# A change to a kernel

A Trainium2 kernel in raw Bass. Each change is traced through the code before it is run; then its result is given, and at the end why.

## The inputs

From the reference program:

~~~python
kernel_name = 'mk_adj_resnorm_d2_adj_r2_01cb90'
~~~

The reference program's inputs, by name, type and shape:

~~~text
x: float32 [128, 128, 128]
adj: float32 [128, 128]
L0_gnn_W1: float32 [256, 128]
L0_gnn_b1: float32 [256]
L0_gnn_g1: float32 [256]
L0_gnn_be1: float32 [256]
L0_gnn_W2: float32 [128, 256]
L0_gnn_b2: float32 [128]
L0_gnn_g2: float32 [128]
L0_gnn_be2: float32 [128]
L1_gnn_Wg0: float32 [128, 128]
L1_gnn_bg0: float32 [128]
L1_gnn_Wg1: float32 [128, 128]
L1_gnn_bg1: float32 [128]
L1_gnn_Wih: float32 [4, 512, 128]
L1_gnn_Whh: float32 [4, 512, 128]
L1_gnn_bih: float32 [4, 512]
L1_gnn_bhh: float32 [4, 512]
~~~

## The kernel

This version passes the check below. Parts that the changes do not touch are left out, as marked.

~~~python
from contextlib import ExitStack
from dataclasses import dataclass
import numpy as np
import concourse.bass as bass
from concourse import mybir
ALU = mybir.AluOpType
ACT = mybir.ActivationFunctionType
AX_X = mybir.AxisListType.X
F32 = mybir.dt.float32
F16 = mybir.dt.float16
P = 128
BANK = 512
CB = BANK // P
GB = 2 * CB
EPS = 1e-5
W_SCALE = 16.0
I, F, G, O = range(4)
T_TILE = 16
@dataclass(frozen=True)
class Unit:
# ... lines 21 to 27 left out
    def last(self):
# ... lines 29 to 33 left out
    def cols(self):
        return BANK if self.p == 1 else self.windows * P
# ... lines 36 to 116 left out
assert TURN_ORDER == ADD_ORDER
def moment_rows(piece):
    return range(0, 3) if piece[1] == 0 else range(3, 4)
def moment_of(tile, r):
    return MOMENT_ORDER.index((tile, 0 if r < 3 else 3))
def resnorm_gnn_kernel(nc, x, adj, W1, b1, g1, be1, W2, b2, g2, be2,
                       Wg0, bg0, Wg1, bg1, Wih, Whh, bih, bhh, out):
    B = x.shape[0]
    H1 = W1.shape[0] // P
    CHUNKS = B // CB
    GROUPS = B // GB
    GCOLS = GB * P
    PERIODS = Wih.shape[0]
    NG = 4 * PERIODS
    TILES = P // T_TILE
    assert x.shape[1:] == (P, P) and H1 == 2 and B == P and GROUPS == 16 and PERIODS == 4
    x_rows = x.rearrange("b n d -> n b d")
    x1_dram = nc.dram_tensor("x1_scratch", [B, P, P], F32, kind="Internal").ap()
    x1_rows = x1_dram.rearrange("b n d -> n b d")
    with ExitStack() as ctx:
        def sb(name, shape, dt=F32):
            return ctx.enter_context(nc.sbuf_tensor(name, shape, dt))
        def sem(name):
            return ctx.enter_context(nc.semaphore(name))
        ident = sb("ident", [P, P])
        ident16 = sb("ident16", [P, P], F16)
        ones = sb("ones", [P, P])
        minus_half = sb("minus_half", [P, 16])
        adj_n = sb("adj_n", [P, P])
        a_norm = sb("a_norm", [P, P])
        tmp_pp = sb("tmp_pp", [P, P])
        adjT = sb("adjT", [P, P])
        ahatT = sb("ahatT", [P, P])
        w1T = sb("w1T", [P, H1, P])
        w2T = sb("w2T", [P, H1, P])
        wg0_sb = sb("wg0_sb", [P, P])
        wg1_sb = sb("wg1_sb", [P, P])
# ... lines 154 to 159 stand in the diff
        bias_tb = sb("bias_tb", [P, P, CB], F16)
        wih = sb("wih", [P, 2, NG * P], F16)
        whh = sb("whh", [P, 2, (NG - 4) * P], F16)
        st1 = sb("st1", [P, H1, CHUNKS, 6])
        st2 = sb("st2", [P, CHUNKS, 6])
        mean_var = sb("mean_var", [P, 3, 2])
        bn_scale = sb("bn_scale", [P, 3])
        bn_shift = sb("bn_shift", [P, 3])
        bn_rstd = sb("bn_rstd", [P, 3])
        store = sb("store", [P, H1, B * P])
        hist = store[:, 1, :].bitcast(F16).rearrange("p (s t b) -> p s t b", s=2, b=B)
        slots = store[:, 0, :].rearrange("p (k n) -> p k n", n=GCOLS)
        ring = sb("ring", [P, 6, GCOLS])
        x_in = ring[:, 0:2, :].rearrange("p k (j n) -> p (k j) n", n=BANK)
        aggT = ring[:, 2, :].rearrange("p (k n) -> p k n", n=BANK)
        relu1 = ring[:, 4:6, :].rearrange("p q (h n) -> p q h n", h=H1)
        res = [ring[:, k, :].rearrange("p (b n) -> p b n", b=GB) for k in range(4)]
        h0T, u1 = (ring[:, k, :].rearrange("p (b n) -> p b n", b=GB) for k in (4, 5))
        x1_tile = [half.rearrange("p k (t n) -> p (k t) n", n=P) for half in
                   [ring[:, 2 * k:2 * k + 2, :] for k in range(3)] + [slots[:, 10 + 2 * k:12 + 2 * k, :] for k in range(3)]]
        X1_RING = len(x1_tile)
        def z_slot(g):
            return slots[:, g, :].rearrange("p (b n) -> p b n", b=GB)
        def gnn16(g):
            return slots[:, g, :].bitcast(F16).rearrange("p (s h n) -> p s h n", s=2, h=2)
        last_gnn16 = slots[:, GROUPS - 2:GROUPS, :].bitcast(F16).rearrange("p g (s h n) -> p g s h n", s=2, h=2)
        CELLS = {2: 3, 3: 3, 4: 4}
        cell_bufs, hid_bufs = {}, {}
        for n, (p, k) in enumerate((p, k) for p, count in CELLS.items() for k in range(count)):
            cell_bufs[p, k] = slots[:, n // 2, n % 2 * BANK:(n % 2 + 1) * BANK]
            hid_bufs[p, k] = slots[:, 5 + n // 2, n % 2 * BANK:(n % 2 + 1) * BANK].bitcast(F16)\
                .rearrange("p (s n) -> p s n", s=2)
        work = sb("work", [P, 10, BANK])
        acts = work[:, 0:8, :].rearrange("p (k g) n -> p k g n", k=2)
        tanh_c = work[:, 8:10, :]
        blocks = work[:, :, :].rearrange("p k (j n) -> p (k j) n", n=P)
        lstm_rows = blocks[:, 0:2 * NG - 4, :]
        w12_rows = blocks[:, 28:32, :]
        vec_rows = blocks[:, 32, :]
        bg_rows = blocks[:, 33:35, :]
        assert 2 * NG - 4 <= 28
# ... lines 201 to 206 stand in the diff
        end_mv = sb("end_mv", [P, 4, 5, 4 * CB])
        ps = ctx.enter_context(nc.psum_tensor("ps", [P, 8, BANK], F32))
        U0, Z, H0, U1, GNN = (3, 4), (5, 6), (7, 3), (4, 5), (6, 7)
        TURN = 6
        ld_adj, ld_w12, ld_wg, ld_vec, ld_bg, ld_lstm = (
            sem(f"ld_{n}") for n in ("adj", "w12", "wg", "vec", "bg", "lstm"))
        consts_done, prep_pe, prep_dve, dinv_done = (
            sem(n) for n in ("consts_done", "prep_pe", "prep_dve", "dinv_done"))
        w_turned, w_hi_done, w_lo_done = sem("w_turned"), sem("w_hi_done"), sem("w_lo_done")
        x_loaded = [sem(f"x_loaded{k}") for k in range(4)]
        agg_summed, agg_copied = sem("agg_summed"), sem("agg_copied")
        chan_summed, chan_stored, chan_stats = sem("chan_summed"), sem("chan_stored"), sem("chan_stats")
        bn_moments, bn_rstd_done, bn_step, bn_ready = (
            sem("bn_moments"), sem("bn_rstd_done"), sem("bn_step"), sem("bn_ready"))
        relu_done, out_summed, out_stored, out_stats = (
            sem("relu_done"), sem("out_summed"), sem("out_stored"), sem("out_stats"))
        res_loaded = [sem(f"res_loaded{k}") for k in range(4)]
        x1_spilled = [sem(f"x1_spilled{k}") for k in range(4)]
        z_ready, z_turned, y_ready, y_stats, ln_var, ln_step, ln_rstd, x1_ready = (
            sem(n) for n in ("z_ready", "z_turned", "y_ready", "y_stats", "ln_var", "ln_step", "ln_rstd",
                             "x1_ready"))
        u0_summed, u0_copied = sem("u0_summed"), sem("u0_copied")
        h0_summed, h0_copied = sem("h0_summed"), sem("h0_copied")
# ... lines 230 to 239 left out
        def split_weights(job):
            if job < PERIODS:
                return wih[:, :, job * BANK:(job + 1) * BANK]
            return whh[:, :, (job - PERIODS) * BANK:(job - PERIODS + 1) * BANK]
# ... lines 244 to 246 left out
        def chunks_by_four(eng, body):
            for c in range(4):
                body(c, c)
            with eng.Fori(1, CHUNKS // 4) as k:
                for q in range(4):
                    body(k * 4 + q, q)
        def columns(buffer, u):
            if u.blocked:
                return buffer[:, 0:BANK].rearrange("k (q t b) -> k t q b", q=4, b=CB)
            if u.p == 1:
                return buffer[:, 0:BANK].rearrange("k (t b) -> k t b", b=CB)
            return buffer[:, 0:u.cols].rearrange("k (w b) -> k w b", b=B)
        def gate_columns(buffer, u):
            if u.blocked:
                return buffer[:, 0:BANK].rearrange("k (g h n) -> k g h n", g=2, h=2)
# ... lines 262 to 264 left out
                n0 = (u.tile - N_GROUPED) * P
                return last_gnn16[:, :, part, :, n0:n0 + P]
            if u.p == 1:
                return gnn16(u.tile // 2)[:, part, u.tile % 2, :].rearrange("k (t b) -> k t b", b=CB)
            return hist[:, part, u.times(), :]
        def unit_output(u, part):
            if u.blocked:
                t0 = 32 * (u.tile - N_GROUPED)
                return hist[:, part, t0:t0 + 32, B - 4 * CB:B].rearrange("k t (q b) -> k t q b", b=CB)
            if u.p == 1:
                return hist[:, part, :, u.tile * CB:(u.tile + 1) * CB]
            if u.last:
                return hist[:, part, u.times(), :]
            return columns(hid_bufs[u.p, u.tile % CELLS[u.p]][:, part, :], u)
        def unit_cell(n):
            u = UNITS[n]
            if u.p == 1:
                return acts[:, n % 2, G, :]
            return cell_bufs[u.p, u.tile % CELLS[u.p]][:, 0:u.cols]
        block = ctx.enter_context(nc.Block())
        @block.sync
        def _(sp):
            sp.dma_start(adj_n[:], adj).then_inc(ld_adj, 16)
# ... lines 288 to 294 stand in the diff
                load_x(c, c)
            sp.wait_ge(consts_done, 1)
            for row, v in ((VB1, b1), (VG1, g1), (VBE1, be1), (VB2, b2), (VG2, g2), (VBE2, be2)):
                sp.dma_start(vec_rows[row:row + v.shape[0] // P, :],
                             v.rearrange("(r p) -> r p", p=P)).then_inc(ld_vec, 16)
            for row, v in ((VIH, bih), (VHH, bhh)):
                sp.dma_start(vec_rows[row:row + NG, :],
                             v.rearrange("a (r p) -> (a r) p", p=P)).then_inc(ld_vec, 16)
            for k, v in enumerate((bg0, bg1)):
                sp.dma_start(bg_rows[:, k, :], v.rearrange("(a n) -> a n", a=1).broadcast_to([P, P]))\
                    .then_inc(ld_bg, 16)
            sp.dma_start(wg0_sb[:], Wg0).then_inc(ld_wg, 16)
            sp.dma_start(wg1_sb[:], Wg1).then_inc(ld_wg, 16)
# ... lines 308 to 316 stand in the diff
                sp.wait_ge(x1_ready, pieces_through(g))
                sp.dma_start(x1_rows[:, g * GB:(g + 1) * GB, :], res[g % 4]).then_inc(x1_spilled[g % 4], 16)
            sp.wait_ge(chan_summed, H1 * CHUNKS)
            for g in range(4):
                load_residual(g)
            for g in range(GROUPS):
                spill(g)
                if 2 <= g < GROUPS - 2:
                    sp.wait_ge(x1_spilled[(g - 2) % 4], 16 * ((g - 2) // 4 + 1))
                    sp.wait_ge(u0_summed, 2 * (g - 1))
                    load_residual(g + 2)
            def load_x1(tile):
                sp.dma_start(x1_tile[tile % X1_RING], x1_dram[:, tile * T_TILE:(tile + 1) * T_TILE, :])\
                    .then_inc(x1_loaded[tile % X1_RING], 16)
            for k in range(4):
                sp.wait_ge(x1_spilled[k], 16 * (GROUPS // 4))
            sp.wait_ge(gnn_summed, 2 * GROUPS)
            sp.wait_ge(gate_done, GATE0[N_EARLY])
            for tile in range(X1_RING):
                load_x1(tile)
            for n, (tile, r) in enumerate(SCALING_ORDER):
                if r < 2:
                    continue
                sp.wait_ge(end_scaled, n + 1)
                rows = slice(0, 3) if r == 2 else slice(3, 4)
                sp.dma_start(
# ... lines 343 to 346 left out
                if r == 3 and tile + X1_RING < TILES:
                    sp.wait_ge(out_written[tile % X1_RING], 32 * (tile // X1_RING + 1))
                    load_x1(tile + X1_RING)
            for k in range(X1_RING):
                sp.wait_ge(out_written[k], 32 * len(range(k, TILES, X1_RING)))
        @block.gpsimd
        def _(pool):
            nc.gpsimd.memset(vec_rows, 0.0).then_inc(consts_done, 1)
            nc.gpsimd.memset(ident[:], 0.0).then_inc(consts_done, 1)
            nc.gpsimd.memset(ident16[:], 0.0).then_inc(consts_done, 1)
            nc.gpsimd.memset(ones[:], 1.0).then_inc(consts_done, 1)
            nc.gpsimd.memset(minus_half[:], -0.5).then_inc(consts_done, 1)
            nc.gpsimd.memset(small[:], 0.0).then_inc(consts_done, 1)
            pool.wait_ge(consts_done, 6)
            for m in (ident, ident16):
                nc.gpsimd.affine_select(out=m[:], in_=m[:], compare_op=ALU.not_equal, fill=1.0, base=0,
                                        pattern=[[-1, P]], channel_multiplier=1).then_inc(consts_done, 1)
            pool.wait_ge(prep_dve, DEG_STEP)
            nc.gpsimd.tensor_tensor(small[:, 4:5], small[:, 3:4], minus_half[:, 0:1], ALU.pow)\
                .then_inc(dinv_done, 1)
            for n, cols in enumerate((slice(0, H1), slice(H1, H1 + 1))):
                pool.wait_ge(bn_moments, H1 if n == 0 else H1 + 1)
                width = cols.stop - cols.start
                nc.gpsimd.tensor_scalar(bn_rstd[:, cols], mean_var[:, cols, 1], EPS, 1.0, ALU.add, ALU.mult)\
# ... lines 371 to 374 left out
            for n, (g, b0, b1) in enumerate(LN_PIECES):
                mv = ln_mv[:, g % 2, :, :]
                pool.wait_ge(ln_var, n + 1)
                nc.gpsimd.tensor_tensor(mv[:, 4, b0:b1], mv[:, 3, b0:b1], minus_half[:, 0:b1 - b0], ALU.pow)\
                    .then_inc(ln_rstd, 1)
                if g == 0:
                    continue
                pool.wait_ge(ln_step, 4 * (n + 1))
                pool.wait_ge(ln_rstd, n + 1)
                if g == 1:
                    pool.wait_ge(x1_ready, n)
                for b in range(GB):
                    row = res[g % 4][:, b, :]
                    last = nc.gpsimd.tensor_scalar(row, row, mv[:, 1, b:b + 1], mv[:, 4, b:b + 1],
                                                   ALU.subtract, ALU.mult)
                last.then_inc(x1_ready, 1)
            for n, piece in enumerate(MOMENT_ORDER):
                rows = moment_rows(piece)
                cols = slice(rows.start * CB, rows.stop * CB)
                pool.wait_ge(end_var, n + 1)
                nc.gpsimd.tensor_tensor(end_mv[:, piece[0] % 4, 4, cols], end_mv[:, piece[0] % 4, 3, cols],
                                        minus_half[:, 0:CB * len(rows)], ALU.pow).then_inc(end_rstd, 1)
        @block.tensor
        def _(pe):
            pe.wait_ge(consts_done, N_CONSTS)
            pe.wait_ge(ld_adj, 16)
# ... lines 401 to 448 stand in the diff
                for h in range(H1):
                    last = nc.tensor.matmul(ps[:, q % 2, :], w2T[:, h, :], relu1[:, q % 2, h, :],
                                            start=(h == 0), stop=(h == H1 - 1))
                last.then_inc(out_summed, 1)
            chunks_by_four(pe, second_layer)
            def lstm_unit(n):
                u = UNITS[n]
                for v in sources(u):
                    pe.wait_ge(lo_done, NUMBER[v] + 1)
                if u.p == 1:
                    pe.wait_ge(gnn_lo_done, 2 * GROUPS if u.blocked else u.tile + 1)
                for j, gate in enumerate(u.gates):
                    q = GATE0[n] + j
                    wait(pe, gate_done, gate_before(q) + 1)
                    acc = gate_columns(ps[:, gate_bank(q), :], u)
                    col = (4 * (u.p - 1) + gate) * P
                    w_hi, w_lo = wih[:, 0, col:col + P], wih[:, 1, col:col + P]
                    x_hi, x_lo = unit_input(u, 0), unit_input(u, 1)
                    nc.tensor.matmul(acc, w_hi, x_hi, start=True, stop=False)
                    nc.tensor.matmul(acc, w_hi, x_lo, start=False, stop=False)
                    last = nc.tensor.matmul(acc, w_lo, x_hi, start=False, stop=u.first)
                    if not u.first:
                        before = Unit(u.p, u.tile, u.s - 1)
# ... lines 472 to 480 left out
                        last = nc.tensor.matmul(acc, w_hi, h_lo, start=False, stop=True)
                    last.then_inc(gate_summed, 1)
            def turn_z(g):
                for h in range(2):
# ... lines 485 to 490 left out
                    for b in range(CB):
                        last = nc.tensor.transpose(ps[:, Z[h], b * P:(b + 1) * P], z_slot(g)[:, h * CB + b, :],
                                                   ident[:])
                    last.then_inc(z_turned, 1)
            def mix_u0(g):
                for h in range(2):
                    pe.wait_ge(x1_ready, 1 + h if g == 0 else pieces_through(g))
                    wait(pe, h0_copied if h == 0 else u1_copied, 2 * g if h == 0 else 2 * g - 1)
                    for b in range(CB):
                        last = nc.tensor.matmul(ps[:, U0[h], b * P:(b + 1) * P], res[g % 4][:, h * CB + b, :],
                                                adjT[:], start=True, stop=True)
                    last.then_inc(u0_summed, 1)
            def layer_h0(g):
                for h in range(2):
# ... lines 505 to 507 left out
                    nc.tensor.matmul(ps[:, H0[h], :], bias_l[:, 0, :], bias_bt[:].rearrange("p b n -> p (b n)"),
                                     start=True, stop=False)
                    nc.tensor.matmul(ps[:, H0[h], :], wg0_sb[:], z_slot(g)[:, h * CB:(h + 1) * CB, :].rearrange(
                        "p b n -> p (b n)"), start=False, stop=True).then_inc(h0_summed, 1)
            def layer_u1(g):
                for h in range(2):
# ... lines 514 to 516 left out
                    for b in range(CB):
                        last = nc.tensor.matmul(ps[:, U1[h], b * P:(b + 1) * P], h0T[:, h * CB + b, :],
                                                wg1_sb[:], start=True, stop=True)
                    last.then_inc(u1_summed, 1)
            def mix_gnn(g):
                for h in range(2):
                    pe.wait_ge(u1_copied, 2 * g + h + 1)
                    if h == 0:
                        wait(pe, y_ready, 2 * min(g + 2, GROUPS - 1) + 2)
                    nc.tensor.matmul(ps[:, GNN[h], :], bias_l[:, 1, :], bias_tb[:].rearrange("p n b -> p (n b)"),
                                     start=True, stop=False)
                    by_time = ps[:, GNN[h], :].rearrange("p (n b) -> p n b", b=CB)
                    for b in range(CB):
                        last = nc.tensor.matmul(by_time[:, :, b], u1[:, h * CB + b, :], adjT[:],
                                                start=False, stop=(b == CB - 1))
                    last.then_inc(gnn_summed, 1)
            def turn_h(tile, r):
                n = TURN_ORDER.index((tile, r))
                if r == 3:
                    pe.wait_ge(lo_done, NUMBER[Unit(4, tile, 3)] + 1)
                else:
                    for v in sources(Unit(4, tile, 0)):
                        pe.wait_ge(lo_done, NUMBER[v] + 1)
                wait(pe, end_added, n - 1)
                for m in range(CB):
                    t = tile * T_TILE + 4 * m + r
                    acc = ps[:, TURN + n % 2, m * P:(m + 1) * P]
                    nc.tensor.matmul(acc, hist[:, 0, t, :], ident16[:], start=True, stop=False)
# ... lines 545 to 550 stand in the diff
            for g in range(GROUPS):
                mix_u0(g)
                if g + 2 < GROUPS:
                    turn_z(g + 2)
                layer_h0(g)
                for n in FILLS[g][:1]:
                    lstm_unit(n)
                layer_u1(g)
                for n in FILLS[g][1:]:
                    lstm_unit(n)
                mix_gnn(g)
            pe.wait_ge(u1_copied, 2 * GROUPS)
            for n in range(N_GROUPED, N_EARLY):
                lstm_unit(n)
            for n in range(N_EARLY, len(UNITS)):
                lstm_unit(n)
                for tile, r in TURNS.get(n, ()):
# ... lines 568 to 600 stand in the diff
                for h in range(H1):
                    nc.scalar.activation(relu1[:, q % 2, h, :], store[:, h, bass.ds(c * BANK, BANK)], ACT.Relu,
                                         bias=bn_shift[:, h:h + 1], scale=bn_scale[:, h:h + 1])\
                        .then_inc(relu_done, 1)
            chunks_by_four(act, relu_chunk)
            act.wait_ge(bn_ready, 2)
            def gates(n):
                u = UNITS[n]
                for j, gate in enumerate(u.gates):
                    q = GATE0[n] + j
                    act.wait_ge(gate_summed, q + 1)
                    if j == 0:
                        wait(act, lo_done, n - 1)
                    row = 4 * (u.p - 1) + gate
                    nc.scalar.activation(acts[:, n % 2, gate, 0:u.cols], ps[:, gate_bank(q), 0:u.cols],
                                         ACT.Tanh if gate == G else ACT.Sigmoid,
                                         bias=gate_bias[:, row:row + 1], scale=1.0 / W_SCALE)\
                        .then_inc(gate_done, 1)
            def tanh_cell(n):
                act.wait_ge(cell_done, n + 1)
                nc.scalar.activation(tanh_c[:, n % 2, 0:UNITS[n].cols], unit_cell(n), ACT.Tanh)\
                    .then_inc(tanh_done, 1)
            def affine_z(g, cols=slice(0, GCOLS)):
                z = slots[:, g, cols]
                nc.scalar.activation(z, z, ACT.Identity, bias=bn_shift[:, H1:H1 + 1],
                                     scale=bn_scale[:, H1:H1 + 1]).then_inc(z_ready, 1)
            def copy_u0(g, h):
                act.wait_ge(u0_summed, 2 * g + h + 1)
                nc.scalar.activation(slots[:, g, h * BANK:(h + 1) * BANK], ps[:, U0[h], :], ACT.Copy)\
                    .then_inc(u0_copied, 1)
            def relu_h0(g, h):
                act.wait_ge(h0_summed, 2 * g + h + 1)
                nc.scalar.activation(h0T[:, h * CB:(h + 1) * CB, :].rearrange("p b n -> p (b n)"), ps[:, H0[h], :],
                                     ACT.Relu).then_inc(h0_copied, 1)
            def copy_u1(g, h):
                act.wait_ge(u1_summed, 2 * g + h + 1)
                nc.scalar.activation(u1[:, h * CB:(h + 1) * CB, :].rearrange("p b n -> p (b n)"), ps[:, U1[h], :],
                                     ACT.Copy).then_inc(u1_copied, 1)
            def gnn_hi(g, h):
                act.wait_ge(gnn_summed, 2 * g + h + 1)
                nc.scalar.activation(gnn16(g)[:, 0, h, :], ps[:, GNN[h], :], ACT.Relu).then_inc(gnn_hi_done, 1)
            affine_z(0, slice(0, BANK))
            affine_z(0, slice(BANK, GCOLS))
            affine_z(1)
            affine_z(2)
            for g in range(GROUPS):
                copy_u0(g, 0)
                copy_u0(g, 1)
                if g + 3 < GROUPS:
                    affine_z(g + 3)
                relu_h0(g, 0)
                relu_h0(g, 1)
                for n in FILLS[g][:1]:
                    gates(n)
                copy_u1(g, 0)
                for n in FILLS[g][:1]:
                    tanh_cell(n)
                copy_u1(g, 1)
                for n in FILLS[g][1:]:
                    gates(n)
                    tanh_cell(n)
                gnn_hi(g, 0)
                gnn_hi(g, 1)
            for n in range(N_GROUPED, len(UNITS)):
                gates(n)
                tanh_cell(n)
# ... lines 667 to 706 stand in the diff
            dve.wait_ge(ld_bg, 32)
            for n in range(2):
                link(nc.vector.tensor_copy(split16[:, 0, :], bg_rows[:, n, :]))
                link(nc.vector.tensor_tensor(split16[:, 1, :], bg_rows[:, n, :], split16[:, 0, :], ALU.subtract))
# ... lines 711 to 728 stand in the diff
                dve.wait_ge(bn_moments, first + n)
                nc.vector.tensor_tensor(bn_scale[:, cols], vec[:, gamma:gamma + n], bn_rstd[:, cols], ALU.mult)\
                    .then_inc(bn_step, 1)
                dve.wait_ge(bn_step, step0 + 1)
                nc.vector.tensor_tensor(bn_shift[:, cols], mean_var[:, cols, 0], bn_scale[:, cols], ALU.mult)\
                    .then_inc(bn_step, 1)
                dve.wait_ge(bn_step, step0 + 2)
                nc.vector.tensor_tensor(bn_shift[:, cols], vec[:, beta:beta + n], bn_shift[:, cols],
                                        ALU.subtract).then_inc(bn_ready, 1)
            dve.wait_ge(chan_stats, H1 * CHUNKS)
            for h in range(H1):
# ... lines 740 to 750 stand in the diff
                                        vec[:, VB2:VB2 + 1], None, ALU.add).then_inc(out_stored, 1)
                dve.wait_ge(out_stored, c + 1)
                nc.vector.bn_stats(st2[:, bass.ds(c, 1), :].rearrange("p c s -> p (c s)"),
                                   store[:, 0, bass.ds(c * BANK, BANK)]).then_inc(out_stats, 1)
            chunks_by_four(dve, store_out)
            dve.wait_ge(out_stats, CHUNKS)
            nc.vector.bn_aggr(mean_var[:, H1, :], st2[:].rearrange("p c s -> p (c s)")).then_inc(bn_moments, 1)
            batch_norm(H1, 1, 4, VG2, VBE2, 2)
            def cell(n):
                u = UNITS[n]
                i, f, gg = (acts[:, n % 2, gate, 0:u.cols] for gate in (I, F, G))
                dve.wait_ge(gate_done, GATE0[n] + 2)
                if u.first:
                    nc.vector.tensor_tensor(unit_cell(n), i, gg, ALU.mult).then_inc(cell_done, 1)
                    return
                c = unit_cell(n)
                nc.vector.tensor_tensor(gg, i, gg, ALU.mult).then_inc(cell_part, 1)
                dve.wait_ge(gate_done, GATE0[n] + 3)
                nc.vector.tensor_tensor(c, f, c, ALU.mult).then_inc(cell_part, 1)
                dve.wait_ge(cell_part, 2 * PART0[n] + 2)
                nc.vector.tensor_tensor(c, gg, c, ALU.add).then_inc(cell_done, 1)
            def hidden(n):
                u = UNITS[n]
# ... lines 774 to 777 left out
                nc.vector.tensor_tensor(hid, hid, tanh_c[:, n % 2, 0:u.cols], ALU.mult).then_inc(hid_done, 1)
# ... lines 779 to 781 left out
                nc.vector.tensor_tensor(lo, columns(hid, u), hi, ALU.subtract).then_inc(lo_done, 1)
            def residual(g, h):
# ... lines 784 to 786 left out
                nc.vector.tensor_tensor(y, ps[:, Z[h], :], y, ALU.add).then_inc(y_ready, 1)
            def moments(stats, mv, steps, steps_before, var_done):
                (even, even_m2), (odd, odd_m2) = ((stats[:, :, k], stats[:, :, k + 1]) for k in (1, 4))
                diff, mean, m2, var = (mv[:, k, :] for k in range(4))
                nc.vector.tensor_tensor(diff, even, odd, ALU.subtract).then_inc(steps, 1)
                nc.vector.scalar_tensor_tensor(m2, even_m2, P * EPS, odd_m2, ALU.add, ALU.add).then_inc(steps, 1)
                dve.wait_ge(steps, steps_before + 1)
                nc.vector.scalar_tensor_tensor(mean, diff, -0.5, even, ALU.mult, ALU.add).then_inc(steps, 1)
                nc.vector.scalar_tensor_tensor(var, diff, 0.25, diff, ALU.mult, ALU.mult).then_inc(steps, 1)
                dve.wait_ge(steps, steps_before + 4)
                nc.vector.scalar_tensor_tensor(var, m2, 1.0 / P, var, ALU.mult, ALU.add).then_inc(var_done, 1)
            def x1_moments(n):
                g, b0, b1 = LN_PIECES[n]
                dve.wait_ge(y_ready, 2 * g + b1 // CB)
                for b in range(b0, b1):
                    nc.vector.bn_stats(ln_stats[:, b, :], res[g % 4][:, b, :]).then_inc(y_stats, 1)
# ... lines 803 to 806 left out
            def x1_scale(n):
# ... lines 808 to 810 left out
                for b in range(b0, b1):
                    row = res[g % 4][:, b, :]
                    last = nc.vector.tensor_scalar(row, row, ln_mv[:, g % 2, 1, b:b + 1], ln_mv[:, g % 2, 4, b:b + 1],
                                                   ALU.subtract, ALU.mult)
                last.then_inc(x1_ready, 1)
            def gnn_lo(g):
                for h in range(2):
                    dve.wait_ge(gnn_hi_done, 2 * g + h + 1)
                    nc.vector.scalar_tensor_tensor(gnn16(g)[:, 1, h, :], ps[:, GNN[h], :], 0.0,
                                                   gnn16(g)[:, 0, h, :], ALU.max, ALU.subtract)\
                        .then_inc(gnn_lo_done, 1)
            def end_add(tile, r):
                n = ADD_ORDER.index((tile, r))
# ... lines 824 to 826 left out
                nc.vector.tensor_tensor(rows, ps[:, TURN + n % 2, :].rearrange("p (m d) -> p m d", m=CB), rows,
                                        ALU.add).then_inc(end_added, 1)
                dve.wait_ge(end_added, n + 1)
                for m in range(CB):
                    nc.vector.bn_stats(end_stats[:, tile % 2, r, m, :], rows[:, m, :]).then_inc(end_stats_done, 1)
            def end_moments(piece):
                n = MOMENT_ORDER.index(piece)
                tile, rows = piece[0], moment_rows(piece)
                dve.wait_ge(end_stats_done, CB * (ADD_ORDER.index((tile, rows.stop - 1)) + 1))
# ... lines 836 to 838 left out
            def end_scale(tile, r):
# ... lines 840 to 843 left out
                for m in range(CB):
                    row = x1_tile[tile % X1_RING][:, 4 * m + r, :]
                    k = r * CB + m
                    last = nc.vector.tensor_scalar(row, row, mean[:, k:k + 1], rstd[:, k:k + 1],
                                                   ALU.subtract, ALU.mult)
                last.then_inc(end_scaled, 1)
# ... lines 850 to 858 left out
            for g in range(GROUPS):
                if g + 2 < GROUPS:
                    residual(g + 2, 0)
                    residual(g + 2, 1)
                    x1_moments(g + 3)
                for n in FILLS[g]:
                    cell(n)
                    hidden(n)
                gnn_lo(g)
            for n in range(N_GROUPED, len(UNITS)):
                cell(n)
                if n < len(UNITS) - 1:
                    for tile, r in ADDS.get(n, ()):
                        end_add(tile, r)
                    for piece in MOMENTS.get(n, ()):
                        end_moments(piece)
                    for tile, r in SCALINGS.get(n, ()):
                        end_scale(tile, r)
                hidden(n)
            n = len(UNITS) - 1
            for tile, r in ADDS[n]:
                end_add(tile, r)
                if (tile, r) in MOMENTS[n]:
# ... lines 882 to 891 stand in the diff
_OUTS = [((128, 128, 128), 'float32')]
def kernel(**inputs):
    import numpy as _np
    import concourse.bacc as _bacc
    from concourse import mybir as _mybir
    from concourse.bass_utils import run_bass_kernel_spmd as _run
    nc = _bacc.Bacc("TRN2", target_bir_lowering=False, num_devices=1)
    arrays, args = {}, []
    for name in _INS:
        a = _np.ascontiguousarray(inputs[name])
        arrays[f"in_{name}_dram"] = a
        args.append(nc.dram_tensor(f"in_{name}_dram", a.shape, _mybir.dt.from_np(a.dtype), kind="ExternalInput").ap())
    for i, (shape, dtype) in enumerate(_OUTS):
        dt = _mybir.dt.from_np(_np.dtype(dtype))
        args.append(nc.dram_tensor(f"out_{i}_dram", shape, dt, kind="ExternalOutput").ap())
    resnorm_gnn_kernel(nc, *args)
    r = _run(nc, [arrays], core_ids=[0])
    got = tuple(r.results[0][f"out_{i}_dram"] for i in range(len(_OUTS)))
    return got[0]
~~~

## The check

Each version is built for the chip and then run in the instruction-level simulator with its race detector on. The run must end, and the outputs must be finite and agree with the reference within bounds. A version can fail by a data race, a semaphore race, a deadlock, NaN or inf, wrong values, a read of memory that it has not written, or a refusal by the build. The simulator fills memory that was never written with NaN and refuses most reads of bytes that still belong to an earlier tile. The race detector takes semaphore waits and drains, with what follows from them, as order. Queue order serves between TensorE's matmuls and transposes, except in the row-tile case below; on another engine it does not order a compute instruction's write after an earlier compute instruction's read, whatever the distance. It also counts as data races, when nothing orders them, two engines on one PSUM bank and 32-partition quadrant, reads included; two matmuls from different row tiles of one tiling mode into one bank and quadrant; and two Pool instructions in which different Q7 cores both read or both write the same 16 partitions, the cores being counted from each operand's start partition. A wait on an engine's compute instruction covers its earlier compute instructions. Most reads of SBUF or PSUM bytes last written under another tensor's name are refused, padding included.

## Change 1, to the kernel above

~~~diff
--- before.py
+++ after.py
@@ -154,6 +154,7 @@
         vec = sb("vec", [P, P])
         gate_bias = sb("gate_bias", [P, NG])
         small = sb("small", [P, 16])
+        row_sums = sb("row_sums", [P, P])
         split16 = sb("split16", [P, 2, P], F16)
         bias_l = sb("bias_l", [P, 2, P], F16)
         bias_bt = sb("bias_bt", [P, CB, P], F16)
@@ -201,6 +202,8 @@
         VB1, VG1, VBE1, VB2, VG2, VBE2, VIH, VHH = 0, 2, 4, 6, 7, 8, 9, 9 + NG
         N_CONSTS = 8
         W_JOBS = (2 * NG - 4) // 4
+        W_JOB_AT = [12 + 2 * job for job in range(W_JOBS)]
+        act_warm = sb("act_warm", [P, 1])
         ln_stats = sb("ln_stats", [P, GB, 6])
         ln_mv = sb("ln_mv", [P, 2, 5, GB])
         end_stats = sb("end_stats", [P, 2, 4, CB, 6])
@@ -288,7 +291,7 @@
             def load_x(c, slot):
                 wait(sp, agg_summed, c - 3)
                 sp.dma_start(x_in[:, slot, :].rearrange("p (b d) -> p b d", b=CB),
-                             x_rows[:, bass.ds(c * CB, CB), :]).then_inc(x_loaded[slot], 16)
+                             x_rows[:, c * CB:(c + 1) * CB, :]).then_inc(x_loaded[slot], 16)
             sp.dma_start(w12_rows[:, 0:2, :], W1.rearrange("(j p) d -> p j d", p=P)).then_inc(ld_w12, 16)
             sp.dma_start(w12_rows[:, 2:4, :].rearrange("p j d -> p (j d)"), W2).then_inc(ld_w12, 16)
             for c in range(4):
@@ -308,9 +311,8 @@
             sp.dma_start(lstm_rows[:, 0:NG, :], Wih.rearrange("a (g p) d -> p (a g) d", p=P)).then_inc(ld_lstm, 16)
             sp.dma_start(lstm_rows[:, NG:2 * NG - 4, :],
                          Whh[1:PERIODS].rearrange("a (g p) d -> p (a g) d", p=P)).then_inc(ld_lstm, 16)
-            with sp.Fori(1, CHUNKS // 4) as k:
-                for slot in range(4):
-                    load_x(k * 4 + slot, slot)
+            for c in range(4, CHUNKS):
+                load_x(c, c % 4)
             def load_residual(g):
                 sp.dma_start(res[g % 4], x_rows[:, g * GB:(g + 1) * GB, :]).then_inc(res_loaded[g % 4], 16)
             def spill(g):
@@ -401,48 +403,44 @@
             nc.tensor.transpose(ps[:, 0, 0:P], adj_n[:], ident[:]).then_inc(prep_pe, 1)
             pe.wait_ge(ld_w12, 32)
             for j in range(4):
-                last = nc.tensor.transpose(ps[:, 3, j * P:(j + 1) * P], w12_rows[:, j, :], ident[:])
+                last = nc.tensor.transpose(ps[:, 7, j * P:(j + 1) * P], w12_rows[:, j, :], ident[:])
             last.then_inc(prep_pe, 1)
-            pe.wait_ge(prep_dve, ADJT_STEP)
-            nc.tensor.matmul(ps[:, 2, 0:P], ones[:], adjT[:], start=True, stop=True).then_inc(prep_pe, 1)
-            pe.wait_ge(ld_vec, 8 * 16)
-            nc.tensor.transpose(ps[:, 1, 0:P], vec_rows, ident[:]).then_inc(prep_pe, 1)
             pe.wait_ge(prep_dve, SCALED_STEP)
             nc.tensor.transpose(ps[:, 4, 0:P], tmp_pp[:], ident[:]).then_inc(prep_pe, 1)
-            pe.wait_ge(prep_dve, PREP_STEPS)
-            def aggregate(k, j):
-                c, q = 4 * k + j, j % 4
-                pe.wait_ge(x_loaded[q], 16 * (k + j // 4 + 1))
+            pe.wait_ge(ld_vec, 8 * 16)
+            nc.tensor.transpose(ps[:, 6, 0:P], vec_rows, ident[:]).then_inc(prep_pe, 1)
+            nc.tensor.matmul(ps[:, 5, 0:P], ones[:], adjT[:], start=True, stop=True).then_inc(prep_pe, 1)
+            def aggregate(c):
+                pe.wait_ge(x_loaded[c % 4], 16 * (c // 4 + 1))
                 wait(pe, agg_copied, c - 1)
                 for b in range(CB):
-                    last = nc.tensor.matmul(ps[:, q % 2, b * P:(b + 1) * P], x_in[:, q, b * P:(b + 1) * P],
+                    last = nc.tensor.matmul(ps[:, c % 2, b * P:(b + 1) * P], x_in[:, c % 4, b * P:(b + 1) * P],
                                             ahatT[:], start=True, stop=True)
                 last.then_inc(agg_summed, 1)
-            def channels(c, q):
+            def channels(c):
                 pe.wait_ge(agg_copied, c + 1)
                 wait(pe, chan_stored, H1 * (c - 1))
                 for h in range(H1):
-                    nc.tensor.matmul(ps[:, 2 + 2 * (q % 2) + h, :], w1T[:, h, :], aggT[:, q % 2, :],
+                    nc.tensor.matmul(ps[:, 2 + 2 * (c % 2) + h, :], w1T[:, h, :], aggT[:, c % 2, :],
                                      start=True, stop=True).then_inc(chan_summed, 1)
-            aggregate(0, 0)
-            for q in range(4):
-                aggregate(0, q + 1)
-                channels(q, q)
-            with pe.Fori(1, CHUNKS // 4 - 1) as k:
-                for q in range(4):
-                    aggregate(k, q + 1)
-                    channels(k * 4 + q, q)
-            for c in range(CHUNKS - 4, CHUNKS):
-                if c + 1 < CHUNKS:
-                    aggregate(c // 4, c % 4 + 1)
-                channels(c, c % 4)
-            pe.wait_ge(ld_lstm, 32)
-            for job in range(W_JOBS):
+            def turn_weights(job):
+                pe.wait_ge(ld_lstm, 32)
                 wait(pe, w_lo_done, job - 1)
                 for j in range(4):
                     last = nc.tensor.transpose(ps[:, 6 + job % 2, j * P:(j + 1) * P],
                                                lstm_rows[:, job * 4 + j, :], ident[:])
                 last.then_inc(w_turned, 1)
+            pe.wait_ge(prep_dve, AHAT_STEP)
+            aggregate(0)
+            pe.wait_ge(prep_dve, W1T_STEP)
+            for c in range(CHUNKS):
+                if c == 1:
+                    pe.wait_ge(prep_dve, RS_STEP)
+                if c + 1 < CHUNKS:
+                    aggregate(c + 1)
+                channels(c)
+                if c in W_JOB_AT:
+                    turn_weights(W_JOB_AT.index(c))
             def second_layer(c, q):
                 pe.wait_ge(relu_done, H1 * (c + 1))
                 wait(pe, out_stored, c - 1)
@@ -545,6 +543,7 @@
                     last = nc.tensor.matmul(acc, hist[:, 1, t, :], ident16[:], start=False, stop=True)
                 last.then_inc(h_turned, 1)
             pe.wait_ge(w_lo_done, W_JOBS)
+            pe.wait_ge(prep_dve, PREP_STEPS)
             pe.wait_ge(out_stored, CHUNKS)
             turn_z(0)
             turn_z(1)
@@ -568,33 +567,30 @@
                     turn_h(tile, r)
         @block.scalar
         def _(act):
-            act.wait_ge(prep_dve, PREP_STEPS)
-            def copy_agg(c, q):
+            act.wait_ge(consts_done, 6)
+            nc.scalar.activation(act_warm[:], ones[:, 0:1], ACT.Sigmoid)
+            def copy_agg(c):
                 act.wait_ge(agg_summed, c + 1)
                 wait(act, chan_summed, H1 * (c - 1))
-                nc.scalar.activation(aggT[:, q % 2, :], ps[:, q % 2, :], ACT.Copy).then_inc(agg_copied, 1)
-            def store_channels(c, q):
+                nc.scalar.activation(aggT[:, c % 2, :], ps[:, c % 2, :], ACT.Copy).then_inc(agg_copied, 1)
+            def store_channels(c):
                 for h in range(H1):
                     act.wait_ge(chan_summed, H1 * c + h + 1)
-                    nc.scalar.activation(store[:, h, bass.ds(c * BANK, BANK)], ps[:, 2 + 2 * (q % 2) + h, :],
+                    nc.scalar.activation(store[:, h, c * BANK:(c + 1) * BANK], ps[:, 2 + 2 * (c % 2) + h, :],
                                          ACT.Identity, bias=vec[:, VB1 + h:VB1 + h + 1])\
                         .then_inc(chan_stored, 1)
-            copy_agg(0, 0)
-            for q in range(4):
-                copy_agg(q + 1, (q + 1) % 4)
-                store_channels(q, q)
-            with act.Fori(1, CHUNKS // 4 - 1) as k:
-                for q in range(4):
-                    copy_agg(k * 4 + q + 1, (q + 1) % 4)
-                    store_channels(k * 4 + q, q)
-            for c in range(CHUNKS - 4, CHUNKS):
-                if c + 1 < CHUNKS:
-                    copy_agg(c + 1, (c + 1) % 4)
-                store_channels(c, c % 4)
-            for job in range(W_JOBS):
+            def weights_hi(job):
                 act.wait_ge(w_turned, job + 1)
                 nc.scalar.activation(split_weights(job)[:, 0, :], ps[:, 6 + job % 2, :], ACT.Copy,
                                      scale=W_SCALE).then_inc(w_hi_done, 1)
+            copy_agg(0)
+            act.wait_ge(prep_dve, VEC_STEP)
+            for c in range(CHUNKS):
+                if c + 1 < CHUNKS:
+                    copy_agg(c + 1)
+                store_channels(c)
+                if c in W_JOB_AT:
+                    weights_hi(W_JOB_AT.index(c))
             act.wait_ge(bn_ready, 1)
             def relu_chunk(c, q):
                 wait(act, out_summed, c - 1)
@@ -667,40 +663,51 @@
         @block.vector
         def _(dve):
             steps = [0]
-            def link(instruction):
+            def step(instruction):
                 instruction.then_inc(prep_dve, 1)
                 steps[0] += 1
+            def link(instruction):
+                step(instruction)
                 dve.wait_ge(prep_dve, steps[0])
-            ident_col = ident[:, 0:1]
             rsum, csum, diag, deg, dinv, sel02, sel01 = (small[:, k:k + 1] for k in range(7))
             dve.wait_ge(consts_done, N_CONSTS)
+            dve.wait_ge(ld_adj, 16)
+            link(nc.vector.tensor_tensor(a_norm[:], adj_n[:], ident[:], ALU.add))
+            step(nc.vector.reduce_sum(rsum, a_norm[:], AX_X))
+            link(nc.vector.tensor_tensor(tmp_pp[:], a_norm[:], ident[:], ALU.mult))
+            step(nc.vector.reduce_sum(diag, tmp_pp[:], AX_X))
             dve.wait_ge(prep_pe, 1)
             link(nc.vector.tensor_copy(adjT[:], ps[:, 0, 0:P]))
-            assert steps[0] == ADJT_STEP
-            link(nc.vector.tensor_tensor(a_norm[:], adj_n[:], ident[:], ALU.add))
             link(nc.vector.tensor_tensor(tmp_pp[:], adjT[:], ident[:], ALU.add))
-            link(nc.vector.reduce_sum(rsum, a_norm[:], AX_X))
             link(nc.vector.reduce_sum(csum, tmp_pp[:], AX_X))
-            link(nc.vector.tensor_tensor(tmp_pp[:], a_norm[:], ident[:], ALU.mult))
-            link(nc.vector.reduce_sum(diag, tmp_pp[:], AX_X))
             link(nc.vector.tensor_tensor(deg, rsum, csum, ALU.add))
             link(nc.vector.tensor_tensor(deg, deg, diag, ALU.subtract))
             assert steps[0] == DEG_STEP
             dve.wait_ge(dinv_done, 1)
             link(nc.vector.tensor_scalar(tmp_pp[:], a_norm[:], dinv, None, ALU.mult))
             assert steps[0] == SCALED_STEP
-            dve.wait_ge(prep_pe, 2)
+            dve.wait_ge(prep_pe, 3)
+            step(nc.vector.tensor_scalar(ahatT[:], ps[:, 4, 0:P], dinv, None, ALU.mult))
+            assert steps[0] == AHAT_STEP
             for h in range(H1):
-                link(nc.vector.tensor_copy(w1T[:, h, :], ps[:, 3, h * P:(h + 1) * P]))
-                link(nc.vector.tensor_copy(w2T[:, h, :], ps[:, 3, (2 + h) * P:(3 + h) * P]))
-            dve.wait_ge(prep_pe, 3)
-            link(nc.vector.tensor_tensor(sel02, ident[:, 0:1], ident[:, 2:3], ALU.add))
+                step(nc.vector.tensor_copy(w1T[:, h, :], ps[:, 7, h * P:(h + 1) * P]))
+            assert steps[0] == W1T_STEP
+            dve.wait_ge(prep_pe, 4)
+            step(nc.vector.tensor_copy(vec[:], ps[:, 6, 0:P]))
+            assert steps[0] == VEC_STEP
+            for h in range(H1):
+                step(nc.vector.tensor_copy(w2T[:, h, :], ps[:, 7, (2 + h) * P:(3 + h) * P]))
+            dve.wait_ge(prep_pe, 5)
+            step(nc.vector.tensor_copy(row_sums[:], ps[:, 5, 0:P]))
+            assert steps[0] == RS_STEP
+            step(nc.vector.tensor_tensor(sel02, ident[:, 0:1], ident[:, 2:3], ALU.add))
             link(nc.vector.tensor_tensor(sel01, ident[:, 0:1], ident[:, 1:2], ALU.add))
-            link(nc.vector.tensor_copy(split16[:, 0, :], ps[:, 2, 0:P]))
-            link(nc.vector.tensor_tensor(split16[:, 1, :], ps[:, 2, 0:P], split16[:, 0, :], ALU.subtract))
+            step(nc.vector.tensor_tensor(gate_bias[:], vec[:, VIH:VIH + NG], vec[:, VHH:VHH + NG], ALU.add))
+            link(nc.vector.tensor_copy(split16[:, 0, :], row_sums[:]))
+            link(nc.vector.tensor_tensor(split16[:, 1, :], row_sums[:], split16[:, 0, :], ALU.subtract))
             link(nc.vector.tensor_scalar(split16[:, 1, :], split16[:, 1, :], ident[:, 1:2], None, ALU.mult))
             for b in range(CB):
-                link(nc.vector.scalar_tensor_tensor(bias_bt[:, b, :], split16[:, 0, :], sel02, split16[:, 1, :],
+                step(nc.vector.scalar_tensor_tensor(bias_bt[:, b, :], split16[:, 0, :], sel02, split16[:, 1, :],
                                                     ALU.mult, ALU.add))
                 link(nc.vector.scalar_tensor_tensor(bias_tb[:, :, b], split16[:, 0, :], sel02, split16[:, 1, :],
                                                     ALU.mult, ALU.add))
@@ -711,18 +718,20 @@
                 link(nc.vector.tensor_scalar(split16[:, 1, :], split16[:, 1, :], ident[:, 2:3], None, ALU.mult))
                 link(nc.vector.scalar_tensor_tensor(bias_l[:, n, :], split16[:, 0, :], sel01, split16[:, 1, :],
                                                     ALU.mult, ALU.add))
-            dve.wait_ge(prep_pe, 4)
-            link(nc.vector.tensor_copy(vec[:], ps[:, 1, 0:P]))
-            link(nc.vector.tensor_tensor(gate_bias[:], vec[:, VIH:VIH + NG], vec[:, VHH:VHH + NG], ALU.add))
-            dve.wait_ge(prep_pe, 5)
-            link(nc.vector.tensor_scalar(ahatT[:], ps[:, 4, 0:P], dinv, None, ALU.mult))
             assert steps[0] == PREP_STEPS
-            def channel_stats(c, q):
+            def channel_stats(c):
                 for h in range(H1):
                     dve.wait_ge(chan_stored, H1 * c + h + 1)
-                    nc.vector.bn_stats(st1[:, h, bass.ds(c, 1), :].rearrange("p c s -> p (c s)"),
-                                       store[:, h, bass.ds(c * BANK, BANK)]).then_inc(chan_stats, 1)
-            chunks_by_four(dve, channel_stats)
+                    nc.vector.bn_stats(st1[:, h, c, :], store[:, h, c * BANK:(c + 1) * BANK]).then_inc(chan_stats, 1)
+            def weights_lo(job):
+                dve.wait_ge(w_hi_done, job + 1)
+                parts = split_weights(job)
+                nc.vector.scalar_tensor_tensor(parts[:, 1, :], ps[:, 6 + job % 2, :], W_SCALE, parts[:, 0, :],
+                                               ALU.mult, ALU.subtract).then_inc(w_lo_done, 1)
+            for c in range(CHUNKS):
+                channel_stats(c)
+                if c in W_JOB_AT:
+                    weights_lo(W_JOB_AT.index(c))
             def batch_norm(first, n, rstd_count, gamma, beta, step0):
                 cols = slice(first, first + n)
                 dve.wait_ge(bn_rstd_done, rstd_count)
@@ -740,11 +749,6 @@
                 nc.vector.bn_aggr(mean_var[:, h, :], st1[:, h, :, :].rearrange("p c s -> p (c s)"))\
                     .then_inc(bn_moments, 1)
             batch_norm(0, H1, 2, VG1, VBE1, 0)
-            for job in range(W_JOBS):
-                dve.wait_ge(w_hi_done, job + 1)
-                parts = split_weights(job)
-                nc.vector.scalar_tensor_tensor(parts[:, 1, :], ps[:, 6 + job % 2, :], W_SCALE, parts[:, 0, :],
-                                               ALU.mult, ALU.subtract).then_inc(w_lo_done, 1)
             def store_out(c, q):
                 dve.wait_ge(out_summed, c + 1)
                 nc.vector.tensor_scalar(store[:, 0, bass.ds(c * BANK, BANK)], ps[:, q % 2, :],
@@ -882,10 +886,13 @@
                     end_moments((tile, r))
             for tile, r in SCALINGS[n]:
                 end_scale(tile, r)
-ADJT_STEP = 1
 DEG_STEP = 9
 SCALED_STEP = 10
-PREP_STEPS = 38
+AHAT_STEP = 11
+W1T_STEP = 13
+VEC_STEP = 14
+RS_STEP = 17
+PREP_STEPS = 39
 _INS = ['x', 'adj', 'L0_gnn_W1', 'L0_gnn_b1', 'L0_gnn_g1', 'L0_gnn_be1', 'L0_gnn_W2', 'L0_gnn_b2',
         'L0_gnn_g2', 'L0_gnn_be2', 'L1_gnn_Wg0', 'L1_gnn_bg0', 'L1_gnn_Wg1', 'L1_gnn_bg1',
         'L1_gnn_Wih', 'L1_gnn_Whh', 'L1_gnn_bih', 'L1_gnn_bhh']
~~~

### Trace

1. Hunks in order.
- SBUF gains `row_sums` [P,P] and `act_warm` [P,1]; the list `W_JOB_AT` is added.
- SP: `load_x` uses a static slice, and its Fori becomes a Python loop over c = 4..31.
- PE: the prep transposes move to banks 0, 7, 4, 6, with the ones matmul in bank 5. `aggregate` and `channels` are unrolled, and `turn_weights` (banks 6 and 7) goes inside the chunk loop. The `PREP_STEPS` wait moves to just before `turn_z`.
- ACT: the `PREP_STEPS` wait becomes `consts_done` 6, a Sigmoid warm-up, and later `VEC_STEP`. `weights_hi` is interleaved.
- DVE: prep is reordered into `step` (no wait) and `link` (wait). `weights_lo` is interleaved.
- Constants: 9, 10, 11, 13, 14, 17, 39.

2. Do the constants match the increments? a_norm 1, rsum 2, tmp_pp 3, diag 4, adjT 5, tmp_pp 6, csum 7, deg 8, deg 9 (DEG), scaled 10, ahatT 11, w1T 12 and 13, vec 14, w2T 15 and 16, row_sums 17. Then sel02 18, sel01 19, gate_bias 20, split16 21 to 23, and four b trips of two, which ends at 31. The bg loop gives four links for each of two n, ending at 39. Every assert holds.

3. Do the unwaited `step` calls leave a DVE hazard? Program order does not make a same-engine read-after-write safe on VectorE, as the Trainium skill's VectorE page says of DRAIN, so each one needs a wait.
- rsum (2) reads a_norm after wait 1; deg (8) reads rsum after wait 7.
- diag (4) reads tmp_pp after wait 3. tmp_pp is rewritten at 6, after `link` 5 has waited for 5, so the earlier read is covered. diag itself is consumed at 9.
- vec (14) is read by gate_bias (20) after wait 19.
- row_sums (17) is read at 21 after the same wait.
- sel02 (18) is also covered by wait 19.
- Each bias_bt step reads split16 and is followed by a bias_tb link. The rewrite of split16 in the bg loop therefore follows wait 31.
- bias_bt and bias_tb are separate tensors, so their outputs do not meet.

4. Inputs of prep. DVE now reads adj_n before anything from PE, and `dve.wait_ge(ld_adj, 16)` is added ahead of it. ident is covered by `consts_done` 8. dinv: Pool waits for 9, DVE waits `dinv_done` 1, and step 11 reads it later still.

5. prep_pe order: adj 1, w12 2, tmp_pp 3, vec_rows 4, ones 5. DVE waits 1 for bank 0, 3 for bank 4 and for w1T in bank 7, 4 for bank 6, and 5 for bank 5. Each wait reaches its producer. Could this cycle? PE needs 10 before its third increment, and DVE reaches 10 with only prep_pe 1 from PE, besides `consts_done`, `ld_adj` and `dinv_done`. PE's fourth needs `ld_vec` 128: six plus two DMAs, issued by SP after `consts_done` 1 alone. No cycle. The ones matmul reads adjT from step 5, under the `SCALED_STEP` wait.

6. First chunk trips and PSUM. aggregate(0) writes bank 0 after 11; the DVE read of bank 0 was step 5. ahatT is step 11. `W1T_STEP` 13 precedes the first channels. At c=0, aggregate(1) uses bank 1 and channels(0) banks 2 and 3, which prep never touches. At c=1, `RS_STEP` 17 comes first; aggregate(2) in bank 0 waits `agg_copied` 1, and channels(1) uses banks 4 and 5, whose DVE reads were steps 11 and 17. DVE may read 6 and 7 during chunk 0 while PE is in 0 to 3 and ACT reads 0 to 3: different banks.

7. Steady state, c=12. PE: aggregate(13) into bank 1 waits `agg_copied` 12, the copy of chunk 11. channels(12) waits `agg_copied` 13 and `chan_stored` 22, the stores of chunk 10 in banks 2 and 3. ACT: copy_agg(13) waits `chan_summed` 24, so channels(11) has finished with aggT slot 1. Last trip c=31: no aggregate; channels(31) waits `agg_copied` 32, which copy_agg(31) gave at ACT's c=30. The queues progress in pairs with no closed circle.

8. Weight jobs: W_JOBS = 7, at c = 12, 14, ..., 24, all below 32. Job 0 writes bank 6, whose prep read was step 14, under wait 17. Job 1 writes bank 7, whose reads end at step 16, under the same wait. Job 2 at c=16 waits `w_lo_done` 1, and DVE gives that after channel_stats(12). ACT's `weights_hi` waits `w_turned`; DVE's `weights_lo` waits `w_hi_done`, so the two readers of a bank never meet. ACT's job 2 read follows PE's wait on job 0's low part. `ld_lstm` DMAs stand in SP before the c ≥ 4 loads, so the wait at c=12 can end. All three engines place the job after the same chunk's work.

9. SP unrolled: load_x(4,0) waits `agg_summed` 1, load_x(31,3) waits 28. Slot c%4 was last read by chunk c−4, whose increment is number c−3. x_loaded waits are 16·(c//4+1), at most 128, matching eight loads per slot. Only one load per slot semaphore is in flight.

10. Removed ACT wait on `PREP_STEPS`: what did it guard? Bias vec is covered by `VEC_STEP` 14 before store_channels(0). bn_shift and bn_scale need `bn_ready`. gate_bias (step 20) precedes bn_ready's DVE producer, so the `bn_ready` 1 wait covers it. The warm-up reads ones, Pool's fourth memset, under `consts_done` 6; act_warm has no reader. For PE, w2T is covered by 17, and bias_l, bias_bt and bias_tb by the moved `PREP_STEPS` wait before the first bias matmul.

11. Moving `weights_lo` before batch_norm: st1 and wih are separate. Banks 6 and 7 are next used by turn_z and GNN, behind `w_lo_done` 7. second_layer's bank 0 waits `relu_done` 2, which follows ACT's copies of both banks. Reuse of work by acts starts after gate matmuls, hence after all transposes.

12. Legality and space. `row_sums[:]` from bank 5 is an fp32 PSUM read by VectorE into SBUF. The split then reads SBUF only, same value. `st1[:, h, c, :]` is [P,6]. Bytes per partition: small tensors up to bias_tb 10688, wih and whh 14336, statistics and moments near 4924, store 131072, ring 24576, work 20480, together about 206076, plus 516 gives about 206592. Against roughly 212992 usable, some 6 KiB stays free. Left-out lines 230 to 239 are not counted. `ADJT_STEP` and `ident_col` have no printed use left.

13. Weighing: every moved read has a producer wait and every reused bank a consumer wait. The riskiest new access is channels(1) writing bank 5 while DVE could still copy the row sums; `pe.wait_ge(prep_dve, RS_STEP)` at c == 1 closes it. Remaining doubt rests on left-out lines. The forecast is a pass.

Verdict before the run: it passes the check (chance of passing: 92 in 100).

### Result

The version passed the check.

## Why change 1 passed

A near version failed with a data race:

~~~text
PsumBankConflict: PSUM bank conflict (core 0): PE WRITE(ps) and the earlier DVE READ(ps) both use PSUM bank 3, partitions 0-31, and nothing orders them: the earlier instruction is DVE instruction #16 and engine PE is only synchronized with DVE instructions through #14.
Prior Instruction I-6913 : DVE TensorCopy out=[dt.float32@w2T_set+128:[[256, 128], [1, 128]]] in=[dt.float32@ps_set+1920:[[4096, 128], [1, 128]]]  update:S[prep_dve]++1
[cut]
~~~

From that version to this one:

~~~diff
--- before.py
+++ after.py
@@ -404,10 +404,10 @@
             pe.wait_ge(ld_w12, 32)
             for j in range(4):
-                last = nc.tensor.transpose(ps[:, 3, j * P:(j + 1) * P], w12_rows[:, j, :], ident[:])
+                last = nc.tensor.transpose(ps[:, 7, j * P:(j + 1) * P], w12_rows[:, j, :], ident[:])
             last.then_inc(prep_pe, 1)
             pe.wait_ge(prep_dve, SCALED_STEP)
             nc.tensor.transpose(ps[:, 4, 0:P], tmp_pp[:], ident[:]).then_inc(prep_pe, 1)
             pe.wait_ge(ld_vec, 8 * 16)
-            nc.tensor.transpose(ps[:, 1, 0:P], vec_rows, ident[:]).then_inc(prep_pe, 1)
+            nc.tensor.transpose(ps[:, 6, 0:P], vec_rows, ident[:]).then_inc(prep_pe, 1)
             nc.tensor.matmul(ps[:, 5, 0:P], ones[:], adjT[:], start=True, stop=True).then_inc(prep_pe, 1)
             def aggregate(c):
@@ -433,5 +433,5 @@
             pe.wait_ge(prep_dve, AHAT_STEP)
             aggregate(0)
-            pe.wait_ge(prep_dve, VEC_STEP)
+            pe.wait_ge(prep_dve, W1T_STEP)
             for c in range(CHUNKS):
                 if c == 1:
@@ -691,10 +691,11 @@
             assert steps[0] == AHAT_STEP
             for h in range(H1):
-                step(nc.vector.tensor_copy(w1T[:, h, :], ps[:, 3, h * P:(h + 1) * P]))
+                step(nc.vector.tensor_copy(w1T[:, h, :], ps[:, 7, h * P:(h + 1) * P]))
+            assert steps[0] == W1T_STEP
             dve.wait_ge(prep_pe, 4)
-            step(nc.vector.tensor_copy(vec[:], ps[:, 1, 0:P]))
+            step(nc.vector.tensor_copy(vec[:], ps[:, 6, 0:P]))
             assert steps[0] == VEC_STEP
             for h in range(H1):
-                step(nc.vector.tensor_copy(w2T[:, h, :], ps[:, 3, (2 + h) * P:(3 + h) * P]))
+                step(nc.vector.tensor_copy(w2T[:, h, :], ps[:, 7, (2 + h) * P:(3 + h) * P]))
             dve.wait_ge(prep_pe, 5)
             step(nc.vector.tensor_copy(row_sums[:], ps[:, 5, 0:P]))
@@ -889,4 +890,5 @@
 SCALED_STEP = 10
 AHAT_STEP = 11
+W1T_STEP = 13
 VEC_STEP = 14
 RS_STEP = 17
~~~

The easiest break is `channels(0)`, which writes `ps[:, 2 + 2 * (c % 2) + h, :]`, banks 2 and 3, before `RS_STEP` has been awaited.

In the near version the W1/W2 transposes sat in bank 3, and PE waited only for `VEC_STEP`, 14. The two `w2T` copies are steps 15 and 16. The message names the copy with output `w2T_set+128` and input `ps_set+1920`, which is 3·512 + 384: the h = 1 copy, step 16. It says that PE is synchronized only through #14. The PE write is not printed; `channels(0)` with h = 1 is likely.

Here `ps[:, 7, j * P:(j + 1) * P]` takes those transposes out of the chunk banks. Bank 7 is next written by `turn_weights(1)` at c = 14, after `pe.wait_ge(prep_dve, RS_STEP)`, 17, at c = 1.

`vec_rows` goes to bank 6 for a like reason: with the wait lowered to `W1T_STEP`, 13, the step 14 read of bank 1 could meet `aggregate(1)` (not run).

The deciding rule is that two engines on one PSUM bank and quadrant need an order between them, reads included. The message applies it, and the Trainium skill's PSUM page states it as a real collision.

On a chip. No chip run of this version is shown, and a pass in the simulator leaves that open.

The trace in hindsight. Step 6 decided it: `channels(0)` uses "banks 2 and 3, which prep never touches". Step 8 closed the later reuse of banks 6 and 7 through wait 17. Step 11 misnames one use: bank 7 is next written by `layer_h0(0)`, since `H0` is (7, 3), and GNN comes later; that write also follows the `w_lo_done` 7 wait, so the conclusion stands. The 39 prep steps, seven jobs at chunks 12 to 24, the load waits 1 to 28 and the 206592 bytes all agree with the code. Step 13 ranked bank 5 at c = 1 as riskiest; that wait is needed, while the near run failed on the neighbouring w2T reads, which steps 6 and 8 cover. Step 12's total leaves out lines 230 to 239, and step 13's remaining doubt rested on left-out lines; the pass settles both for the build and the simulator.

To carry over. When setup work is overlapped with a main loop, list each PSUM bank that setup still reads, and check that the wait before the loop's first write to that bank reaches the last of those reads, not only the reads whose results the loop needs.
